# A change to a kernel

A Trainium2 kernel in raw Bass. Each change is traced through the code before it is run; then its result is given, and at the end why.

## The inputs

From the reference program:

~~~python
kernel_name = 'mk_xattn_ffn_d1_seqx_r2_817f7c'
~~~

The reference program's inputs, by name, type and shape:

~~~text
x: float32 [4, 1024, 512]
ctx_1024: float32 [4, 1024, 512]
L0_ffn_W_r: float32 [512, 512]
L0_ffn_W_k: float32 [512, 512]
L0_ffn_W_v: float32 [512, 512]
L0_ffn_mu_r: float32 [512]
L0_ffn_mu_k: float32 [512]
~~~

## The kernel

This version passes the check below. Parts that the changes do not touch are left out, as marked.

~~~python
import concourse.bass as bass
from concourse import mybir
from contextlib import ExitStack
FP32 = mybir.dt.float32
BF16 = mybir.dt.bfloat16
FP16 = mybir.dt.float16
FP8 = mybir.dt.float8e5
FP8E4 = mybir.dt.float8e4
U8 = mybir.dt.uint8
FP32R = mybir.dt.float32r
ALU = mybir.AluOpType
ACT = mybir.ActivationFunctionType
B, N, C = 4, 1024, 512
P = 128
KC = C // P
JT = N // P
SEG, W = P // B, N * B // P
SKEW = 3
LV = SEG // JT
PADR = SKEW * (LV - 1)
ROWS = N + PADR
TB = 64
NT = 1120
NBLK = -(-NT // TB)
LEN = [min(TB, NT - TB * k) for k in range(NBLK)]
RING = 2 * TB
HALF = TB // 2
RAW = 4
RR = 8
BIG = 1e30
GAIN = 2.0**113
INSIDE, BESIDE = 120, 36
SPREAD, DIAG, UP = 2.0**-96, 2.0**-116, 2.0**-100
MAGIC = 12582912.0
NTILE = B * N // P
NIB = N // P
GT = 4
NG = NTILE // GT
FT = 2
FW = FT * P
FG = NTILE // FT
GB = JT // FT
assert NT % 2 == 0 and NT - 3 >= N - 1 + SKEW * (SEG - 1) and NBLK % 2 == 0 and N % TB == 0
MAP_AFTER = {(1, 3): (0, 1), (2, 3): (2,), (3, 3): (3,), (4, 2): (4,), (5, 1): (5,), (5, 3): (6,), (6, 2): (7,),
             (7, 0): (8,), (7, 3): (9,)}
PREP = {10: (7, 6), 11: (5, 4), 12: (3, 2), 13: (1, 0)}
WPREP = {14: range(0, 4), 15: range(4, 8), 16: range(8, 12)}
UC = 2
STAGES = tuple(range(N // P - UC, -1, -UC))
UNITS = [(c, b) for c in STAGES for b in range(B)]
EARLY = len(UNITS) - B
STAGE_BLOCK = [P * c // TB for c in STAGES]
LATER = EARLY - B
UNIT_AT = {STAGE_BLOCK[u // B] - 1 - u % B: u for u in range(LATER)}
UNIT_AT.update({STAGE_BLOCK[u // B] - u % B: u for u in range(LATER + 1, EARLY)})
ENDING = 9
BUILD_AFTER = {0: 1, 2: 2, 6: 3}
EBANK = (2, 3, 6, 7)
def pair(buf, r, lo, hi):
    ring = buf.shape[1]
    r %= ring
    if r == ring - 1:
        return buf[:, ring - 1::-(ring - 1), lo:hi]
    return buf[:, r:r + 2, lo:hi]
def pair_down(buf, r):
    r %= buf.shape[1]
    return buf[:, r:r + 2, W - 1::-1]
def dtw_ffn_kernel(nc, x, ctx_in, w_r, w_k, w_v, mu_r, mu_k, out):
    with ExitStack() as es:
        def sb(name, shape, dt=FP32):
            return es.enter_context(nc.sbuf_tensor(name, shape, dt))
        def sem(name):
            return es.enter_context(nc.semaphore(name))
        d_scr = nc.dram_tensor("d_scratch", (B * ROWS + NT - N, N), FP32, kind="Internal").ap()
        ch_scr = nc.dram_tensor("choice_scratch", (NBLK - 2, P, TB * (W + 1)), BF16, kind="Internal").ap()
        cnt_scr = nc.dram_tensor("count_scratch", (2 * P, NT), FP32, kind="Internal").ap()
        part_scr = nc.dram_tensor("part_scratch", (NIB, P, B, 2, C), FP32R, kind="Internal").ap()
        reg_a = sb("reg_a", [P, KC * B * N])
        with nc.sbuf_tensor("reg_b", [P, 30176], FP32) as reg_b:
            pass
        def operand(name, words):
            return sb(name, [P, words], FP32R)
        with nc.sbuf_tensor("before_halves", [P, 4096], FP32), nc.sbuf_tensor("halves", [P, 8 * C], FP32R) as halves:
            halves = halves.rearrange("p (a q c) -> p a q c", a=4, q=2)
        wT = [operand("w_high_part", 3 * KC * C), operand("w_low_part", 3 * KC * C)]
        slot = [operand("slot0", 4 * UC * C), operand("slot1", 4 * UC * C)]
        xk = [operand("xk_high", KC * FW), operand("xk_low", KC * FW)]
        kact = [operand("kact_high", KC * FW), operand("kact_low", KC * FW)]
        xr = [operand("xr_high", KC * FW), operand("xr_low", KC * FW)]
        sb("above", [P, 30176 - 6 * KC * C - 8 * UC * C - 6 * KC * FW])
        xk, kact, xr = ([t.rearrange("p (k t) -> p k t", k=KC) for t in x] for x in (xk, kact, xr))
        wT = [t.rearrange("p (m k c) -> p m k c", m=3, k=KC) for t in wT]
# ... lines 93 to 101 left out
        magic = sb("magic", [P, 3])
# ... lines 103 to 121 left out
        padm = sb("padm", [P, NT - N], BF16)
# ... lines 123 to 125 left out
        etmp = sb("etmp", [P, 4, C])
        def part(region, at, size, pattern=None, dt=FP32, **dims):
            a = region[:, at:at + size]
            if dt != FP32:
                a = a.bitcast(dt)
            return a.rearrange(pattern, **dims) if pattern else a
        filler = iota1[:, 0:C // 2].bitcast(BF16)
        xnT = part(reg_a, 0, KC * B * N, "p (k t) -> p k t", k=KC)
        acc = part(reg_a, 0, NTILE * C, "p (n c) -> p n c", n=NTILE)
# ... lines 135 to 140 left out
        raw = part(reg_b, 16512, RAW * TB * W // 2, "p (t w) -> p t w", FP16, t=RAW * TB)
        raw_bytes = part(reg_b, 16512, RAW * TB * W // 2, "p (t w z) -> p t w z", FP8, t=RAW * TB, w=W)
        raw_up, raw_leaves = raw_bytes[:, :, :, 0], raw_bytes[:, :, :, 1]
        choice = part(reg_b, 20608, RING * (W + 1) // 2, "p (t w) -> p t w", BF16, t=RING)
# ... lines 145 to 153 left out
        at = 6 * KC * C + 8 * UC * C + 6 * KC * FW
# ... lines 155 to 159 left out
        sig = [etmp[:, 2], etmp[:, 3]]
        sqj = work[:, 0:C]
        dist = work[:, :]
        mix = etmp[:, 0:2, :].rearrange("p a (k t) -> p (a k) t", t=FW)
        ps = [es.enter_context(nc.psum_tensor(f"ps{n}", [P, 512], FP32)) for n in range(8)]
# ... lines 165 to 183 left out
        aa_ready = sem("aa_ready")
        dve_step = sem("dve_step")
        d_in_psum = sem("d_in_psum")
        d_taken = sem("d_taken")
        d_staged = sem("d_staged")
        level_written = [sem(f"level_written{g}") for g in range(JT)]
        level_loaded = [sem(f"level_loaded{g}") for g in range(JT)]
        d_written = [sem(f"d_written{a}") for a in range(4)]
        d_loaded = [sem("d_loaded0"), sem("d_loaded1")]
        late_loaded = sem("late_loaded")
        fwd_block = sem("fwd_block")
        choice_mapped = sem("choice_mapped")
        choice_written = [sem("choice_written0"), sem("choice_written1")]
        choice_loaded = [sem("choice_loaded0"), sem("choice_loaded1")]
        halves_high = sem("halves_high")
        halves_in_psum = sem("halves_in_psum")
        halves_low = sem("halves_low")
        halves_written = [sem(f"halves_written{a}") for a in range(4)]
        w_in_psum = sem("w_in_psum")
        w_high = sem("w_high")
        w_rest = sem("w_rest")
        w_split = sem("w_split")
        bwd_block = sem("bwd_block")
        bwd_half = sem("bwd_half")
        bwd_ending = sem("bwd_ending")
# ... lines 209 to 223 left out
        late_pm_ready = sem("late_pm_ready")
# ... lines 225 to 234 left out
        mix_high = sem("mix_high")
        mix_split = sem("mix_split")
# ... lines 237 to 243 left out
        v_in_psum = sem("v_in_psum")
        rv_ready = sem("rv_ready")
        y_ready = sem("y_ready")
        y_written = sem("y_written")
        x_level = x.rearrange("b (g p) c -> g p b c", p=P)
        x_h = x.rearrange("b (g q p) c -> (b g) p q c", q=GT, p=P)
        out_h = out.rearrange("b (g q p) c -> (b g) p q c", q=FT, p=P)
# ... lines 251 to 253 left out
        TURN_BANK = (4, 5, 7)
        TURN_X = {g: GT * (g + (g > 0)) for g in range(JT)}
        TURN_CTX = {n: GT if n == 0 else GT * (JT + n) for n in range(NIB)}
        JOBS = JT + 2 * B * (NIB - 1)
        def written(n, h, b):
            o = 2 * B * (n - 1) + B * h + b
            return d_written[o % 4], 16 * (o // 4 + 1)
        def skewed(stage, b):
            return bass.AP(cnt_scr.tensor, SEG * b * NT + SKEW * (SEG - 1) + P * STAGES[stage] + 1,
                           [[NT - SKEW, SEG], [P * NT - 1, 2], [1, P * UC]])
        LATE = P + SKEW * SEG // 2
        def rows_needed(k):
            return min((TB * k + LEN[k] - 1) // P, NIB - 1)
        def lanes_from(b, lane, t, lanes, steps):
            q = SEG - 1 - lane
            return bass.AP(d_scr.tensor, (PADR + ROWS * b + t - SKEW * q) * N + W * q,
                           [[SKEW * N - W, lanes], [N, steps], [1, W]])
        block = es.enter_context(nc.Block())
        @block.sync
        def _(sp):
            def load_x(g):
                sp.dma_start(xs[g], x_level[g]).then_inc(x_loaded[g], 16)
            def load_ctx(n):
                if n >= 2:
                    sp.wait_ge(turned_in_psum, TURN_CTX[n - 2] + B)
                    sp.wait_ge(aa_ready, B * (n - 1))
                sp.dma_start(ctxn[n % 2], ctx_h[n]).then_inc(ctx_loaded[n % 2], 16)
            def load_level(g):
                sp.wait_ge(level_written[g], 16)
                for k in range(2):
                    t = max(TB * k, SKEW * LV * g)
                    if t >= TB * (k + 1):
                        continue
                    first = k == 0 or t > TB
                    for b in range(B):
                        lane = SEG - LV * (g + 1)
                        sp.dma_start(dring[SEG * b + lane:SEG * b + lane + LV, k, t - TB * k:TB, 0:W],
                                     lanes_from(b, lane, t, LV, TB * (k + 1) - t))\
                          .then_inc(level_loaded[g] if first else d_loaded[1], 16)
            load_x(0)
            load_ctx(0)
# ... lines 295 to 309 left out
            for k in range(2, NBLK):
# ... lines 311 to 323 left out
                else:
                    for b in range(B):
                        sp.wait_ge(*written(n, 0, b))
                        sp.wait_ge(*written(n, 1, b))
                        sp.dma_start(dring[SEG * b:SEG * b + SEG, k % 2, 0:LEN[k], 0:W],
                                     lanes_from(b, 0, TB * k, SEG, LEN[k])).then_inc(d_loaded[k % 2], 16)
                while at < min(NIB - 1, n + 3):
                    at += 1
# ... lines 332 to 345 left out
            for g in range(NG):
                sp.dma_start(acc[:, GT * g:GT * g + GT], x_h[g]).then_inc(x_again[g], 16)
            def load_choice(k):
                sp.dma_start(choice[:, TB * (k % 2):TB * (k % 2) + TB, :].rearrange("p t w -> p (t w)"), ch_scr[k])\
                  .then_inc(choice_loaded[k % 2], 16)
            sp.wait_ge(choice_written[0], 16 * (NBLK // 2 - 1))
            sp.wait_ge(choice_written[1], 16 * (NBLK // 2 - 1))
            sp.wait_ge(fwd_block, NBLK + 1)
            for k in reversed(range(NBLK)):
                i = NBLK - 1 - k
                sp.wait_ge(bwd_block, i + 1)
                if k >= 2:
                    load_choice(k - 2)
                sp.wait_ge(cnt_rounded, i + 1)
                sp.dma_start(cnt_h[:, :, TB * k:TB * k + LEN[k]], cnt[:, k % 2, :, 0:LEN[k]])\
                  .then_inc(cnt_written[k % 2], 16)
                if k in STAGE_BLOCK:
                    stage = STAGE_BLOCK.index(k)
                    sp.wait_ge(cnt_written[1], 16 * (i // 2 + 1))
                    sp.wait_ge(cnt_written[0], 16 * ((i + 1) // 2))
                    if stage:
                        sp.wait_ge(path_in_psum, stage)
                    for b in range(B if stage < len(STAGES) - 1 else B // 2):
                        sp.dma_start(cun[SEG * b:SEG * b + SEG], skewed(stage, b)).then_inc(cun_loaded, 16)
            for g in range(FG):
                sp.wait_ge(y_ready, FT * (g + 1))
                sp.dma_start(out_h[g], acc[:, FT * g:FT * g + FT]).then_inc(y_written, 16)
            sp.wait_ge(y_written, 16 * FG)
        @block.gpsimd
        def _(pool):
            steps = [0]
            def after(ins):
                steps[0] += 1
                ins.then_inc(pool_chain, 1)
                pool.wait_ge(pool_chain, steps[0])
            after(pool.memset(ident[:, :], 0.0))
            after(pool.affine_select(out=ident[:, :], in_=ident[:, :], compare_op=ALU.not_equal, fill=1.0,
                                     base=0, pattern=[[-1, P]], channel_multiplier=1))
            after(pool.iota(iota1[:, :], pattern=[[1, N]], base=1, channel_multiplier=0,
                            allow_small_or_imprecise_dtypes=True))
            after(pool.memset(tiny[:, :], 1e-34))
            after(pool.memset(one[:, :], 1.0))
            after(pool.tensor_copy(identw[:, :], ident[:, :]))
            after(pool.memset(sel[:, :, :], 1.0))
            after(pool.affine_select(out=sel[:, :, :], in_=sel[:, :, :], compare_op=ALU.is_ge, fill=0.0,
                                     base=0, pattern=[[-3, B], [0, P]], channel_multiplier=1))
            after(pool.affine_select(out=sel[:, :, :], in_=sel[:, :, :], compare_op=ALU.is_ge, fill=0.0,
                                     base=2, pattern=[[3, B], [0, P]], channel_multiplier=-1))
            pool.memset(eps[:, :], 1e-5).then_inc(const_ready, 1)
            after(pool.memset(dring[:, :, :, :], 0.0))
# ... lines 396 to 398 left out
            pool.dma_start(d_scr[B * ROWS:B * ROWS + NT - N].rearrange("i c -> (i c)").rearrange("(p c) -> p c", p=P),
                           dring[:, 0, 0:(NT - N) * N // P // W, 0:W]).then_inc(pad_written, 16)
            after(pool.memset(rrow[:, :, :], BIG))
            for b in range(B):
# ... lines 403 to 421 left out
            for g in range(JT):
# ... lines 423 to 429 left out
                after(pool.tensor_copy(bs[:, a, :, 1], bbr[:, a]))
                after(pool.tensor_tensor(bs[:, a, :, 2], bbr[:, a], bs[:, a, :, 1], ALU.subtract))
                pool.sem_inc(bs_ready, 1)
            pool.wait_ge(turned_in_psum, TURN_X[5] + GT)
            after(pool.memset(part(reg_b, 22720, 2 * pitch), 0.0))
            after(pool.memset(beside[:, :, 1], BESIDE))
            r = NT % RING
            after(pool.memset(ring[:, r, 1:W + 2], GAIN))
            for b in range(B):
                q = ring[SEG * b:SEG * b + SEG, r, W + 1:W + 2]
                after(pool.affine_select(out=q, in_=q, compare_op=ALU.not_equal, fill=-GAIN, base=1 - SEG,
                                         pattern=[[0, 1]], channel_multiplier=1))
            after(pool.memset(choice[:, :, W:W + 1], 0.0))
            pool.sem_inc(zero_ready, 1)
            def load_parts(u):
                c, b = UNITS[u]
                if u >= EARLY + 2:
                    pool.wait_ge(exp_in_psum, JT * (u - EARLY - 1))
                elif u >= 2:
                    pool.wait_ge(early_in_psum, JT * (u - 1))
                pool.dma_start(parts[u % 2], part_scr[c:c + UC, :, b].rearrange("i p q c -> p i q c"))\
                  .then_inc(parts_loaded[u % 2], 16)
            for a in range(4):
                pool.wait_ge(halves_written[a], 16 * NIB)
            pool.wait_ge(fwd_block, NBLK + 1)
            pool.wait_ge(choice_mapped, NBLK - 2)
            load_parts(0)
            load_parts(1)
            for u in range(EARLY):
                if u >= 1:
                    load_parts(u + 1)
                if u % B == B - 1 and u < LATER:
                    pool.wait_ge(cun_loaded, 16 * B * (u // B + 2))
                tile = JT * UNITS[u][1]
                for h in range(2):
                    if u < B:
                        pool.wait_ge(x_again[tile // GT + h], 16)
                    pool.wait_ge(early_taken, JT * u + 4 * h + 4)
                    if u:
                        pool.wait_ge(early_added[h], 16 * u)
                    pool.dma_start(acc[:, tile + 4 * h:tile + 4 * h + 4], estage[h],
                                   accum_op=ALU.add).then_inc(early_added[h], 16)
            load_parts(EARLY + 1)
            def low_mix(g, m, dst):
                for h in range(2):
                    n = 4 * g + 2 * m + h
                    pool.wait_ge(mix_high, n + 1)
                    pool.tensor_tensor(dst[1][:, 2 * h:2 * h + 2], mix[:, 2 * h:2 * h + 2],
                                       dst[0][:, 2 * h:2 * h + 2].bitcast(FP32), ALU.subtract).then_inc(mix_split, 1)
            low_mix(0, 0, xk)
            low_mix(0, 1, xr)
            for g in range(FG):
                for h in range(2):
                    n = 2 * g + h
                    pool.wait_ge(k_high, n + 1)
                    pool.tensor_tensor(kact[1][:, 2 * h:2 * h + 2], krelu[h].rearrange("p (k t) -> p k t", t=FW),
                                       kact[0][:, 2 * h:2 * h + 2].bitcast(FP32), ALU.subtract).then_inc(k_ready, 1)
                if g + 1 < FG:
                    low_mix(g + 1, 0, xk)
                    low_mix(g + 1, 1, xr)
                if g in (2, 6):
                    load_parts(EARLY + 2 + g // 4)
        @block.scalar
        def _(act):
            def first_deviation(g):
                act.wait_ge(stats_ready, g + 1)
                if g >= 4:
                    act.wait_ge(xn_ready, GT * (g - 3))
                act.activation(sd[:, g % 4], mv[:, g % 4, :, 1], ACT.Sqrt, bias=eps[:, 0:1]).then_inc(sd_ready, 1)
            def take_turned(q, dst):
                act.wait_ge(turned_in_psum, q + 1)
                act.activation(dst, ps[TURN_BANK[q % 3]][:, :].rearrange("p (k t) -> p k t", k=KC), ACT.Copy)\
                   .then_inc(turned, 1)
            def row_squares(n):
                act.wait_ge(ctx_loaded[n % 2], 16 * (n // 2 + 1))
                if n >= 2:
                    act.wait_ge(d_taken, JT + 2 * B * (n - 2))
                for b in range(B):
                    if B * n + b:
                        act.wait_ge(aa_ready, B * n + b)
                    act.activation(sqj, ctxn[n % 2][:, b], ACT.Square, accum_out=aa[:, n % 2, b:b + 1])\
                        .then_inc(aa_ready, 1)
            def take_level(g):
                for b in range(B):
                    take_turned(TURN_X[g] + b, xnT[:, :, N * b + P * g:N * b + P * g + P])
            def take_rows(n):
                if n >= 2:
                    act.wait_ge(d_in_psum, JT + 2 * B * (n - 2))
                for b in range(B):
                    take_turned(TURN_CTX[n] + b, ctxT[n % 2][:, :, P * b:P * b + P])
            def column_terms(g):
                act.wait_ge(bbt_in_psum, g + 1)
                act.activation(bbT[:, P * g:P * g + P], ps[6][0:3 * B, 0:P], ACT.Copy, scale=-0.5).then_inc(bbt_ready, 1)
            def level_out(g):
                if g >= 2:
# ... lines 525 to 532 left out
                act.wait_ge(d_taken, g + 1)
                act.activation(dst, dst, ACT.Sqrt, bias=tiny[:, 0:1]).then_inc(d_staged, 1)
                act.wait_ge(d_staged, g + 1)
                act.dma_start(d_h[PADR:PADR + P, :, P * g:P * g + P], dst.rearrange("p (b c) -> p b c", b=B))\
                   .then_inc(level_written[g], 16)
            def distances_out(n, h, b):
                o = 2 * B * (n - 1) + B * h + b
                if o < 4:
                    act.wait_ge(level_written[JT - 2 + o // 2], 16)
                else:
                    act.wait_ge(d_written[o % 4], 16 * (o // 4))
                act.wait_ge(aa_ready, B * (n + 1))
                dst = dstage[:, o % 4]
                act.wait_ge(d_in_psum, JT + o + 1)
                act.activation(dst, ps[(JT + o) % 4][:, :], ACT.Relu, bias=aa[:, n % 2, b:b + 1], scale=-2.0)\
                   .then_inc(d_taken, 1)
                act.wait_ge(d_taken, JT + o + 1)
                act.activation(dst, dst, ACT.Sqrt, bias=tiny[:, 0:1]).then_inc(d_staged, 1)
                act.wait_ge(d_staged, JT + o + 1)
                act.dma_start(d_h[PADR + P * n:PADR + P * n + P, b, C * h:C * h + C], dst)\
                   .then_inc(d_written[o % 4], 16)
            def map_choices(k):
                act.wait_ge(fwd_block, k + 2)
                if k >= 2:
                    act.wait_ge(choice_written[k % 2], 16 * (k // 2))
                act.activation(choice[:, TB * (k % 2):TB * (k % 2) + LEN[k], 0:W],
                               raw[:, TB * (k % RAW):TB * (k % RAW) + LEN[k], :], ACT.Relu, bias=magic[:, 2:3],
                               scale=SPREAD).then_inc(choice_mapped, 1)
                if k < NBLK - 2:
                    act.wait_ge(choice_mapped, k + 1)
                    act.dma_start(ch_scr[k], choice[:, TB * (k % 2):TB * (k % 2) + TB, :]
                                  .rearrange("p t w -> p (t w)")).then_inc(choice_written[k % 2], 16)
            act.wait_ge(const_ready, 1)
            act.activation(minus[:, :], ident[:, :], ACT.Copy, scale=-1.0).then_inc(minus_ready, 1)
            first_deviation(0)
            first_deviation(1)
            take_level(0)
            first_deviation(2)
            take_rows(0)
# ... lines 572 to 595 left out
            def split_rows(c):
# ... lines 597 to 599 left out
                for b in range(B):
                    if q >= B:
                        act.wait_ge(halves_written[b], 16 * (q // B))
                    act.activation(halves[:, b, 0], ctxn[c % 2][:, b], ACT.Copy).then_inc(halves_high, 1)
                for b in range(B):
                    act.wait_ge(halves_in_psum, q + b + 1)
                    act.activation(halves[:, b, 1], ps[6 + b % 2][:, :], ACT.Copy).then_inc(halves_low, 1)
                    act.wait_ge(halves_low, q + b + 1)
                    act.dma_start(part_scr[c, :, b].bitcast(FP32), halves[:, b].bitcast(FP32)).then_inc(halves_written[b], 16)
            def split_weights(n):
                at = (slice(None), n // KC, slice(None), slice(P * (n % KC), P * (n % KC) + P))
                bank = ps[6 + n % 2][:, :].rearrange("p (k t) -> p k t", k=KC)
                act.wait_ge(w_in_psum, n + 1)
                act.activation(wT[0][at], bank, ACT.Copy).then_inc(w_high, 1)
                act.wait_ge(w_rest, n + 1)
                act.activation(wT[1][at], bank, ACT.Copy).then_inc(w_split, 1)
            for k in range(10, NBLK):
                for c in PREP.get(k, ()):
# ... lines 618 to 625 left out
            def after(ins):
                steps[0] += 1
                ins.then_inc(dist_step, 1)
                act.wait_ge(dist_step, steps[0])
            def path_part(u, i, step):
                b = u % B
                if step == 0:
                    after(act.activation(dist, iota1[:, :], ACT.Abs, bias=path[:, 0, i, b:b + 1], scale=2.0))
                elif step == 1:
                    after(act.activation(dist, dist, ACT.Relu, bias=path[:, 1, i, b:b + 1]))
                else:
                    act.activation(pm[u % 2][:, i], dist, ACT.Relu, bias=one[:, 0:1], scale=-1.0).then_inc(pm_ready, 1)
                    act.wait_ge(pm_ready, UC * u + i + 1)
            def take_early(u, m):
                q = JT * u + m
                if u and m % 4 == 0:
                    act.wait_ge(early_added[m // 4], 16 * u)
                act.wait_ge(early_in_psum, q + 1)
                act.activation(estage[m // 4][:, m % 4], ps[EBANK[m % 4]][:, :], ACT.Copy).then_inc(early_taken, 1)
            for k in reversed(range(NBLK)):
# ... lines 646 to 652 left out
                m = n if k else HALF
                act.activation(hist[:, k % 2, 0:m], ring_bytes[:, at:at + m, 1:W + 1], ACT.Copy).then_inc(hist_ready, 1)
                u = UNIT_AT.get(k)
                more = u is not None and u % B < B - 1
# ... lines 657 to 664 left out
                act.activation(cmid[:, :, 0:n], ps[k % 2][:, 0:2 * n].rearrange("p (t q) -> p q t", q=2), ACT.Identity,
                               bias=magic[:, 0:1], scale=1.0 / INSIDE).then_inc(cnt_taken, 1)
                if i >= 2:
                    act.wait_ge(cnt_written[k % 2], 16 * (i // 2))
# ... lines 669 to 691 left out
            for a in range(2):
                act.wait_ge(cnt_written[a], 16 * (NBLK // 2))
            act.wait_ge(path_in_psum, len(STAGES) - 1)
            for b in range(B // 2, B):
                act.dma_start(cun[SEG * b:SEG * b + SEG], skewed(len(STAGES) - 1, b)).then_inc(cun_loaded, 16)
            def deviation(g):
                act.wait_ge(stats2_ready, g + 1)
                if g >= 2:
                    act.wait_ge(xn2_ready, FT * (g - 1))
                act.activation(sd[:, g % 4, 0:FT], mv[:, g % 4, 0:FT, 1], ACT.Sqrt, bias=eps[:, 0:1])\
                    .then_inc(sd2_ready, 1)
            def take_transposes(g):
                act.wait_ge(border_ready, g + 1)
                for n in range(FT * g, FT * g + FT):
                    act.wait_ge(t2_in_psum, n + 1)
                    act.activation(xT[:, :, 1 + P * (n % FT):1 + P * (n % FT) + P],
                                   ps[2 + n % 2][:, :].rearrange("p (k t) -> p k t", k=KC), ACT.Copy)\
                       .then_inc(t2_ready, 1)
            def high_mix(g, m, dst):
                if g:
                    act.wait_ge(r_in_psum if m else k_in_psum, FT * g)
                for h in range(2):
                    n = 4 * g + 2 * m + h
                    act.wait_ge(mix_ready, 2 * (n + 1))
                    act.activation(dst[0][:, 2 * h:2 * h + 2], mix[:, 2 * h:2 * h + 2], ACT.Copy).then_inc(mix_high, 1)
            def sigmoid(n):
                act.wait_ge(r_in_psum, n + 1)
                if n >= 2:
                    act.wait_ge(y_ready, n - 1)
                act.activation(sig[n % 2], ps[6][:, :], ACT.Sigmoid).then_inc(sig_ready, 1)
            deviation(0)
            take_transposes(0)
# ... lines 724 to 726 left out
            for g in range(FG):
                for h in range(2):
                    n = 2 * g + h
                    act.wait_ge(k_in_psum, n + 1)
                    if g:
                        act.wait_ge(k_ready, n - 1)
                    act.activation(krelu[h], ps[4 + h][:, :], ACT.Relu).then_inc(k_relu_done, 1)
                    act.wait_ge(k_relu_done, n + 1)
                    act.activation(krelu[h], krelu[h], ACT.Square).then_inc(k_squared, 1)
                    act.wait_ge(k_squared, n + 1)
                    if g:
                        act.wait_ge(v_in_psum, FT * g)
                    act.activation(kact[0][:, 2 * h:2 * h + 2], krelu[h].rearrange("p (k t) -> p k t", t=FW), ACT.Copy)\
                       .then_inc(k_high, 1)
# ... lines 741 to 750 left out
        def _(pe):
            def busy(n, bank):
                for _ in range(n):
                    pe.matmul(ps[bank][:, :], identw[:, :], filler, start=True, stop=True)
            def turn(q, src):
                if q >= 3:
                    pe.wait_ge(turned, q - 2)
                for k in range(KC):
                    last = pe.transpose(ps[TURN_BANK[q % 3]][:, P * k:P * k + P], src[:, P * k:P * k + P], ident[:, :])
                last.then_inc(turned_in_psum, 1)
            def turn_level(g, tiles):
                for b in tiles:
                    pe.wait_ge(xn_ready, GT * g + b + 1)
                    turn(TURN_X[g] + b, xs[g][:, b])
            def turn_rows(n):
                pe.wait_ge(ctx_loaded[n % 2], 16 * (n // 2 + 1))
                for b in range(B):
                    turn(TURN_CTX[n] + b, ctxn[n % 2][:, b])
            def level_terms(g):
                pe.wait_ge(bs_ready, g + 1)
                if g:
                    pe.wait_ge(bbt_ready, g)
                pe.matmul(ps[6][0:3 * B, 0:P], bs[:, g % 2].rearrange("p b j -> p (b j)"), identw[:, :], start=True, stop=True)\
                  .then_inc(bbt_in_psum, 1)
# ... lines 775 to 788 left out
            def distances(n, h, b):
                q = JT + 2 * B * (n - 1) + B * h + b
                pe.wait_ge(d_taken, q - 3)
                for k in range(KC):
                    pe.matmul(ps[q % 4][:, :], ctxT[n % 2][:, k, P * b:P * b + P],
                              xnT[:, k, N * b + C * h:N * b + C * h + C], start=(k == 0), stop=False)
                pe.matmul(ps[q % 4][:, :], sel[:, b, :], bbT[:, C * h:C * h + C], start=False, stop=True)\
                  .then_inc(d_in_psum, 1)
# ... lines 797 to 843 left out
            def row_counts(stage):
                pe.wait_ge(cun_loaded, 16 * B * (stage + 1))
                if stage:
                    pe.wait_ge(dist_step, 4 * B * (stage - 1) * UC // 2 + stage)
                for q in range(2):
                    for i in range(UC):
# ... lines 850 to 857 left out
            def early_expand(u):
                c, b = UNITS[u]
                pe.wait_ge(pm_ready, UC * (u + 1))
                pe.wait_ge(parts_loaded[u % 2], 16 * (u // 2 + 1))
                for m in range(JT):
# ... lines 863 to 873 left out
            for k in reversed(range(NBLK)):
# ... lines 875 to 877 left out
                for lo, hi in ((0, n),) if k else ((HALF, TB), (0, HALF)):
# ... lines 879 to 887 left out
                    for j in range(W):
                        cells = hist[:, k % 2, lo:hi, j].unsqueeze(2).broadcast_to([P, hi - lo, 2])
                        last = pe.matmul(sums, identb[:, :], cells, start=False, stop=(j == W - 1))
                last.then_inc(cnt_in_psum, 1)
# ... lines 892 to 897 left out
            busy(16, 5)
            row_counts(len(STAGES) - 1)
            busy(8, 5)
            def expand(g):
                b = g // GB
                u = EARLY + b
                pe.wait_ge(parts_loaded[u % 2], 16 * (u // 2 + 1))
                for n in range(FT * g, FT * g + FT):
                    if n >= 2:
                        pe.wait_ge(xmid_ready, n - 1)
                    j = P * (n % JT)
                    for i in range(UC):
                        pe.wait_ge(late_pm_ready, UC * (b + (n >= 2 * FT)) + i + 1)
                        for h in range(2):
                            last = pe.matmul(ps[n % 2][:, :], pm[u % 2][:, i, j:j + P], parts[u % 2][:, i, h],
                                             start=(i == 0 and h == 0), stop=(i == UC - 1 and h == 1))
                    last.then_inc(exp_in_psum, 1)
            def transposes(g):
                for n in range(FT * g, FT * g + FT):
                    pe.wait_ge(xn2_ready, n + 1)
                    if n >= 2:
                        pe.wait_ge(t2_ready, n - 1)
                    for k in range(KC):
                        last = pe.transpose(ps[2 + n % 2][:, P * k:P * k + P], xn2[:, n % FT, P * k:P * k + P],
                                            ident[:, :])
                    last.then_inc(t2_in_psum, 1)
            def product(dst, a, at_a, b, at_b):
                terms = [(i, j, c) for c in range(KC) for i, j in ((0, 0), (0, 1), (1, 0))]
                for i, j, c in terms:
                    last = pe.matmul(dst, a[i][at_a(c)], b[j][at_b(c)], start=((i, j, c) == terms[0]),
                                     stop=((i, j, c) == terms[-1]))
                return last
            every = slice(None)
            pe.wait_ge(cnt_rounded, NBLK)
            pe.wait_ge(early_taken, JT * EARLY)
            pe.wait_ge(path_ready, 1)
# ... lines 934 to 939 left out
            for g in range(FG):
                pe.wait_ge(mix_split, 4 * g + 2)
                for h in range(2):
                    if g:
                        pe.wait_ge(k_relu_done, 2 * (g - 1) + h + 1)
                    for q in range(2):
                        m = P * (2 * h + q)
                        last = product(ps[4 + h][:, FW * q:FW * q + FW], wT, lambda c: (every, 1, c, slice(m, m + P)),
                                       xk, lambda c: (every, c))
                    last.then_inc(k_in_psum, 1)
                if g + 1 < FG:
                    transposes(g + 1)
                if g + 2 < FG:
                    expand(g + 2)
                pe.wait_ge(mix_split, 4 * g + 4)
                for n in range(FT * g, FT * g + FT):
                    t = P * (n % FT)
                    if n:
                        pe.wait_ge(sig_ready, n)
                    product(ps[6][:, :], xr, lambda c: (every, c, slice(t, t + P)),
                            wT, lambda c: (every, 0, c)).then_inc(r_in_psum, 1)
                    pe.wait_ge(k_ready, 2 * (g + 1))
                    if n:
                        pe.wait_ge(rv_ready, n)
                    product(ps[7][:, :], kact, lambda c: (every, c, slice(t, t + P)),
                            wT, lambda c: (every, 2, c)).then_inc(v_in_psum, 1)
        @block.vector
        def _(dve):
            steps = [0]
            def after(ins):
                steps[0] += 1
                ins.then_inc(dve_step, 1)
                dve.wait_ge(dve_step, steps[0])
            def stats(src, g, tiles, ready):
                for q in range(tiles):
                    last = dve.bn_stats(stat[:, q], src[:, q])
                after(last)
                for q in range(tiles):
                    last = dve.bn_aggr(mv[:, g % 4, q], stat[:, q])
                after(last)
                dve.sem_inc(ready, 1)
            def normalise(dst, src, g, tiles, sd_sem, ready):
                dve.wait_ge(sd_sem, g + 1)
                after(dve.reciprocal(rstd[:, g % 4, 0:tiles], sd[:, g % 4, 0:tiles]))
                for q in range(tiles):
                    dve.tensor_scalar(dst[:, q], src[:, q], mv[:, g % 4, q, 0:1], rstd[:, g % 4, q:q + 1],
                                      ALU.subtract, ALU.mult).then_inc(ready, 1)
            def split_squares(g):
                a = g % 2
                col = bb[:, GT * g:GT * g + GT]
                after(dve.tensor_tensor(bbq[:, a], rstd[:, g % 4], rstd[:, g % 4], ALU.mult))
                dve.scalar_tensor_tensor(col, mv[:, g % 4, :, 1], float(C), bbq[:, a], ALU.mult, ALU.mult)\
                   .then_inc(bb_ready, 1)
# ... lines 993 to 1001 left out
            dve.wait_ge(mu_loaded, 32)
            after(dve.tensor_scalar(omu[:, :, :], mu[:, :, :], -1.0, 1.0, ALU.mult, ALU.add))
            dve.wait_ge(zero_ready, 1)
            dve.sem_clear(dve_step)
            for t in range(NT):
                r = t % RR
                k = t // TB
                if t % (SKEW * LV) == 0 and t // (SKEW * LV) < JT:
                    dve.wait_ge(level_loaded[t // (SKEW * LV)], 16 * B)
                if t == TB:
                    dve.wait_ge(d_loaded[1], 16 * B * -(-TB // (SKEW * LV)))
                elif t % TB == 0 and k >= 2:
                    dve.wait_ge(d_loaded[k % 2], 16 * B * (k // 2 + (k % 2 * -(-TB // (SKEW * LV)) or 1)))
                if t == LATE:
                    dve.wait_ge(late_loaded, 16 * B)
                if t:
                    dve.wait_ge(dve_step, 4 * t - 1)
                if t % TB == 2 and k >= RAW:
                    dve.wait_ge(choice_mapped, k - RAW + 1)
                if t % TB == 3:
                    dve.sem_inc(fwd_block, 1)
                dve.tensor_tensor(mrow[:, r, 0:W], rrow[:, (r - 1) % RR, 1:W + 1], rrow[:, (r - 1) % RR, 0:W],
                                  ALU.min).then_inc(dve_step, 1)
                dve.stream_shuffle(rrow[:, (r + 2) % RR, 0:1], rrow[:, (r - 1) % RR, W + 1:W + 2],
                                   list(range(1, SEG)) + [0]).then_inc(dve_step, 1)
                dve.wait_ge(dve_step, 4 * t + 1)
                dve.tensor_tensor_scan(rrow[:, r, 1:W + 2], mrow[:, r, :], dring[:, k % 2, t % TB, :],
                                       rrow[:, r, 0:1], ALU.min, ALU.add).then_inc(dve_step, 1)
                if t % 2 == 0:
                    dve.tensor_tensor(pair_down(raw_up, t - 2), pair(rrow, r - 3, 1, W + 1),
                                      pair(rrow, r - 3, 0, W), ALU.is_lt, saturate=False).then_inc(dve_step, 1)
                else:
                    dve.tensor_tensor(pair_down(raw_leaves, t - 3), pair(mrow, r - 3, 0, W),
                                      pair(rrow, r - 3, 0, W), ALU.is_le, saturate=False).then_inc(dve_step, 1)
            dve.wait_ge(dve_step, 4 * NT)
            dve.sem_inc(fwd_block, 1)
            dve.sem_clear(dve_step)
            for a in range(2):
                k = NBLK - 2 + a
                rows = choice[:, TB * a:TB * a + LEN[k], 0:W]
                dve.wait_ge(choice_mapped, k + 1)
                dve.tensor_tensor(rows, rows, padm[:, TB * a:TB * a + LEN[k]].unsqueeze(2).broadcast_to([P, LEN[k], W]),
                                  ALU.max).then_inc(dve_step, 1)
            dve.wait_ge(dve_step, 2)
            dve.wait_ge(zero_ready, 2)
            dve.sem_clear(dve_step)
            for t in reversed(range(NT)):
                k, i = t // TB, NT - 1 - t
                if i:
                    dve.wait_ge(dve_step, 2 * i - 1)
                if i and t % TB == TB - 1:
                    if k < NBLK - 2:
                        dve.wait_ge(choice_loaded[k % 2], 16 * ((NBLK - 1 - k) // 2))
                    dve.sem_inc(bwd_block, 1)
                if t == HALF - 1:
                    dve.sem_inc(bwd_half, 1)
                if t == ENDING:
                    dve.sem_inc(bwd_ending, 1)
                if t % TB == TB - 1 and k < NBLK - 2:
                    dve.wait_ge(hist_ready, NBLK - 2 - k)
                dve.tensor_tensor_scan(ring_out[:, t % RING, 1:W + 2], choice[:, t % RING, :],
                                       ring[:, (t + 1) % RING, 1:W + 2], ring[:, (t + 1) % RING, 0:1],
                                       ALU.max, ALU.mult).then_inc(dve_step, 1)
                dve.stream_shuffle(ring[:, (t - 1) % RING, 0:1], ring[:, (t + 1) % RING, W + 1:W + 2],
                                   [SEG - 1] + list(range(SEG - 1))).then_inc(dve_step, 1)
            dve.wait_ge(dve_step, 2 * NT)
            dve.sem_inc(bwd_block, 1)
            dve.sem_clear(dve_step)
            steps[0] = 0
            dve.wait_ge(path_in_psum, len(STAGES))
            dve.wait_ge(pm_ready, UC * EARLY)
            after(dve.tensor_copy(path[:, :, :, :],
                                  ps[4][:, 0:2 * UC * B].rearrange("p (q i b) -> p q i b", q=2, i=UC)))
            dve.sem_inc(path_ready, 1)
            built = [0]
            def build(b, lo, hi):
                if b < 2:
                    dve.wait_ge(early_in_psum, JT * (EARLY + b - 1))
                else:
                    dve.wait_ge(exp_in_psum, JT * (b - 1))
                for i in range(UC):
                    if built[0]:
                        dve.wait_ge(late_pm_ready, built[0])
                    built[0] += 1
                    after(dve.tensor_scalar(tpre[:, lo:hi], iota1[:, lo:hi], path[:, 1, i, b:b + 1], None, ALU.is_ge))
                    dve.scalar_tensor_tensor(pm[(EARLY + b) % 2][:, i, lo:hi], iota1[:, lo:hi], path[:, 0, i, b:b + 1],
                                             tpre[:, lo:hi], ALU.is_le, ALU.mult).then_inc(late_pm_ready, 1)
            def mid(g):
                if g % GB == 0:
                    for h in range(2):
                        dve.wait_ge(early_added[h], 16 * (EARLY - B + g // GB + 1))
                for n in range(FT * g, FT * g + FT):
                    dve.wait_ge(exp_in_psum, n + 1)
                    dve.tensor_tensor(acc[:, n], acc[:, n], ps[n % 2][:, :], ALU.add)\
                       .then_inc(xmid_ready, 1)
                dve.wait_ge(xmid_ready, FT * (g + 1))
                stats(acc[:, FT * g:FT * g + FT], g, FT, stats2_ready)
            def mid_norm(g):
                if g == 0:
                    for h in range(2):
                        dve.wait_ge(early_added[h], 16 * EARLY)
                if g:
                    dve.wait_ge(t2_in_psum, FT * g)
                normalise(xn2, acc[:, FT * g:FT * g + FT], g, FT, sd2_ready, xn2_ready)
            def border(g):
                if g % GB == 0:
                    after(dve.memset(xT[:, :, 0:1], 0.0))
                else:
                    after(dve.tensor_copy(xT[:, :, 0:1], xT[:, :, FW:FW + 1]))
                dve.sem_inc(border_ready, 1)
            def token_shift(g, k):
                m = 1 - k
                dve.wait_ge(t2_ready, FT * (g + 1))
                if 2 * g + k:
                    dve.wait_ge(mix_split, 4 * g + 2 * k)
                for c in range(KC):
                    dve.tensor_scalar(mix[:, c], xT[:, c, 0:FW], omu[:, m, c:c + 1], None, ALU.mult)\
                       .then_inc(mix_half, 1)
                for c in range(KC):
                    dve.wait_ge(mix_half, KC * (2 * g + k) + c + 1)
                    dve.scalar_tensor_tensor(mix[:, c], xT[:, c, 1:FW + 1], mu[:, m, c:c + 1], mix[:, c],
                                             ALU.mult, ALU.add).then_inc(mix_ready, 1)
                dve.wait_ge(mix_ready, KC * (2 * g + k + 1))
            def output(n):
                dve.wait_ge(sig_ready, n + 1)
                dve.wait_ge(v_in_psum, n + 1)
                dve.tensor_tensor(sig[n % 2], ps[7][:, :], sig[n % 2], ALU.mult).then_inc(rv_ready, 1)
                dve.wait_ge(rv_ready, n + 1)
                dve.tensor_tensor(acc[:, n], acc[:, n], sig[n % 2], ALU.add).then_inc(y_ready, 1)
            build(0, 0, 2 * FW)
            mid(0)
            mid_norm(0)
            border(0)
            token_shift(0, 0)
            token_shift(0, 1)
            border(1)
            mid(1)
            mid_norm(1)
            build(0, 2 * FW, N)
            for g in range(FG):
                if g + 1 < FG:
                    token_shift(g + 1, 0)
                if g + 2 < FG:
                    mid(g + 2)
                output(FT * g)
                if g + 2 < FG:
                    mid_norm(g + 2)
                if g + 1 < FG:
                    token_shift(g + 1, 1)
                if g + 2 < FG:
                    border(g + 2)
                output(FT * g + 1)
                if g in BUILD_AFTER:
                    build(BUILD_AFTER[g], 0, N)
_INS = ["x", "ctx_1024", "L0_ffn_W_r", "L0_ffn_W_k", "L0_ffn_W_v", "L0_ffn_mu_r", "L0_ffn_mu_k"]
def kernel(**inputs):
# ... lines 1158 to 1163 left out
    for name in _INS:
        a = _np.ascontiguousarray(inputs[name])
        arrays[f"in_{name}"] = a
        args.append(nc.dram_tensor(f"in_{name}", a.shape, _mybir.dt.from_np(a.dtype), kind="ExternalInput").ap())
    out = nc.dram_tensor("out_y", (4, 1024, 512), _mybir.dt.float32, kind="ExternalOutput").ap()
# ... lines 1169 to 1171 left out
~~~

## The check

Each version is built for the chip and then run in the instruction-level simulator with its race detector on. The run must end, and the outputs must be finite and agree with the reference within bounds. A version can fail by a data race, a semaphore race, a deadlock, NaN or inf, wrong values, a read of memory that it has not written, or a refusal by the build. The simulator fills memory that was never written with NaN and refuses most reads of bytes that still belong to an earlier tile.

## Change 1, to the kernel above

~~~diff
--- before.py
+++ after.py
@@ -25,6 +25,7 @@
 LEN = [min(TB, NT - TB * k) for k in range(NBLK)]
 RING = 2 * TB
 HALF = TB // 2
+TIP = 8
 RAW = 4
 RR = 8
 BIG = 1e30
@@ -193,6 +194,9 @@
         late_loaded = sem("late_loaded")
         fwd_block = sem("fwd_block")
         choice_mapped = sem("choice_mapped")
+        fwd_tip = sem("fwd_tip")
+        tip_below = sem("tip_below")
+        padded = sem("padded")
         choice_written = [sem("choice_written0"), sem("choice_written1")]
         choice_loaded = [sem("choice_loaded0"), sem("choice_loaded1")]
         halves_high = sem("halves_high")
@@ -367,10 +371,14 @@
                         sp.wait_ge(path_in_psum, stage)
                     for b in range(B if stage < len(STAGES) - 1 else B // 2):
                         sp.dma_start(cun[SEG * b:SEG * b + SEG], skewed(stage, b)).then_inc(cun_loaded, 16)
-            for g in range(FG):
+            for g in range(FG - 1):
                 sp.wait_ge(y_ready, FT * (g + 1))
                 sp.dma_start(out_h[g], acc[:, FT * g:FT * g + FT]).then_inc(y_written, 16)
-            sp.wait_ge(y_written, 16 * FG)
+            for q, lo, hi in ((0, 0, C), (1, 0, C // 2), (1, C // 2, C)):
+                n = NTILE - FT + q
+                sp.wait_ge(y_ready, n + 1 + (lo > 0))
+                sp.dma_start(out_h[FG - 1, :, q, lo:hi], acc[:, n, lo:hi]).then_inc(y_written, 16)
+            sp.wait_ge(y_written, 16 * (FG + 2))
         @block.gpsimd
         def _(pool):
             steps = [0]
@@ -449,6 +457,11 @@
                     pool.wait_ge(early_in_psum, JT * (u - 1))
                 pool.dma_start(parts[u % 2], part_scr[c:c + UC, :, b].rearrange("i p q c -> p i q c"))\
                   .then_inc(parts_loaded[u % 2], 16)
+            pool.wait_ge(choice_mapped, NBLK - 1)
+            for b in range(B):
+                q = choice[SEG * b:SEG * b + SEG, 0:TB, 0:W]
+                pool.affine_select(out=q, in_=q, compare_op=ALU.is_ge, fill=UP, base=SKEW * (SEG - 1) - 1,
+                                   pattern=[[-1, TB], [0, W]], channel_multiplier=-SKEW).then_inc(padded, 1)
             for a in range(4):
                 pool.wait_ge(halves_written[a], 16 * NIB)
             pool.wait_ge(fwd_block, NBLK + 1)
@@ -470,13 +483,13 @@
                     pool.dma_start(acc[:, tile + 4 * h:tile + 4 * h + 4], estage[h],
                                    accum_op=ALU.add).then_inc(early_added[h], 16)
             load_parts(EARLY + 1)
-            def low_mix(g, m, dst):
-                for h in range(2):
+            def low_mix(g, m, dst, halves=range(2)):
+                for h in halves:
                     n = 4 * g + 2 * m + h
                     pool.wait_ge(mix_high, n + 1)
                     pool.tensor_tensor(dst[1][:, 2 * h:2 * h + 2], mix[:, 2 * h:2 * h + 2],
                                        dst[0][:, 2 * h:2 * h + 2].bitcast(FP32), ALU.subtract).then_inc(mix_split, 1)
-            low_mix(0, 0, xk)
+            low_mix(0, 0, xk, range(1))
             low_mix(0, 1, xr)
             for g in range(FG):
                 for h in range(2):
@@ -552,11 +565,18 @@
                 act.dma_start(d_h[PADR + P * n:PADR + P * n + P, b, C * h:C * h + C], dst)\
                    .then_inc(d_written[o % 4], 16)
             def map_choices(k):
+                lo = 0
+                if k == NBLK - 1:
+                    lo = LEN[k] - TIP
+                    act.wait_ge(fwd_tip, 1)
+                    act.activation(choice[:, TB * (k % 2):TB * (k % 2) + lo, 0:W],
+                                   raw[:, TB * (k % RAW):TB * (k % RAW) + lo, :], ACT.Relu, bias=magic[:, 2:3],
+                                   scale=SPREAD).then_inc(tip_below, 1)
                 act.wait_ge(fwd_block, k + 2)
                 if k >= 2:
                     act.wait_ge(choice_written[k % 2], 16 * (k // 2))
-                act.activation(choice[:, TB * (k % 2):TB * (k % 2) + LEN[k], 0:W],
-                               raw[:, TB * (k % RAW):TB * (k % RAW) + LEN[k], :], ACT.Relu, bias=magic[:, 2:3],
+                act.activation(choice[:, TB * (k % 2) + lo:TB * (k % 2) + LEN[k], 0:W],
+                               raw[:, TB * (k % RAW) + lo:TB * (k % RAW) + LEN[k], :], ACT.Relu, bias=magic[:, 2:3],
                                scale=SPREAD).then_inc(choice_mapped, 1)
                 if k < NBLK - 2:
                     act.wait_ge(choice_mapped, k + 1)
@@ -907,7 +927,7 @@
                         pe.wait_ge(xmid_ready, n - 1)
                     j = P * (n % JT)
                     for i in range(UC):
-                        pe.wait_ge(late_pm_ready, UC * (b + (n >= 2 * FT)) + i + 1)
+                        pe.wait_ge(late_pm_ready, UC * (b + (n >= FT) + (n >= 2 * FT)) + i + 1)
                         for h in range(2):
                             last = pe.matmul(ps[n % 2][:, :], pm[u % 2][:, i, j:j + P], parts[u % 2][:, i, h],
                                              start=(i == 0 and h == 0), stop=(i == UC - 1 and h == 1))
@@ -961,8 +981,9 @@
                     pe.wait_ge(k_ready, 2 * (g + 1))
                     if n:
                         pe.wait_ge(rv_ready, n)
-                    product(ps[7][:, :], kact, lambda c: (every, c, slice(t, t + P)),
-                            wT, lambda c: (every, 2, c)).then_inc(v_in_psum, 1)
+                    for lo, hi in ((0, C),) if n < NTILE - 1 else ((0, C // 2), (C // 2, C)):
+                        product(ps[7][:, lo:hi], kact, lambda c: (every, c, slice(t, t + P)),
+                                wT, lambda c: (every, 2, c, slice(lo, hi))).then_inc(v_in_psum, 1)
         @block.vector
         def _(dve):
             steps = [0]
@@ -1020,6 +1041,8 @@
                     dve.wait_ge(choice_mapped, k - RAW + 1)
                 if t % TB == 3:
                     dve.sem_inc(fwd_block, 1)
+                if t == NT - TIP + 3:
+                    dve.sem_inc(fwd_tip, 1)
                 dve.tensor_tensor(mrow[:, r, 0:W], rrow[:, (r - 1) % RR, 1:W + 1], rrow[:, (r - 1) % RR, 0:W],
                                   ALU.min).then_inc(dve_step, 1)
                 dve.stream_shuffle(rrow[:, (r + 2) % RR, 0:1], rrow[:, (r - 1) % RR, W + 1:W + 2],
@@ -1036,11 +1059,14 @@
             dve.wait_ge(dve_step, 4 * NT)
             dve.sem_inc(fwd_block, 1)
             dve.sem_clear(dve_step)
-            for a in range(2):
-                k = NBLK - 2 + a
-                rows = choice[:, TB * a:TB * a + LEN[k], 0:W]
-                dve.wait_ge(choice_mapped, k + 1)
-                dve.tensor_tensor(rows, rows, padm[:, TB * a:TB * a + LEN[k]].unsqueeze(2).broadcast_to([P, LEN[k], W]),
+            at = TB * ((NBLK - 1) % 2)
+            for lo, hi in ((0, LEN[-1] - TIP), (LEN[-1] - TIP, LEN[-1])):
+                rows = choice[:, at + lo:at + hi, 0:W]
+                if lo:
+                    dve.wait_ge(choice_mapped, NBLK)
+                else:
+                    dve.wait_ge(tip_below, 1)
+                dve.tensor_tensor(rows, rows, padm[:, TB + lo:TB + hi].unsqueeze(2).broadcast_to([P, hi - lo, W]),
                                   ALU.max).then_inc(dve_step, 1)
             dve.wait_ge(dve_step, 2)
             dve.wait_ge(zero_ready, 2)
@@ -1057,6 +1083,8 @@
                     dve.sem_inc(bwd_half, 1)
                 if t == ENDING:
                     dve.sem_inc(bwd_ending, 1)
+                if t == TB * (NBLK - 1) - 1:
+                    dve.wait_ge(padded, B)
                 if t % TB == TB - 1 and k < NBLK - 2:
                     dve.wait_ge(hist_ready, NBLK - 2 - k)
                 dve.tensor_tensor_scan(ring_out[:, t % RING, 1:W + 2], choice[:, t % RING, :],
@@ -1124,15 +1152,19 @@
                 dve.wait_ge(mix_ready, KC * (2 * g + k + 1))
             def output(n):
                 dve.wait_ge(sig_ready, n + 1)
-                dve.wait_ge(v_in_psum, n + 1)
-                dve.tensor_tensor(sig[n % 2], ps[7][:, :], sig[n % 2], ALU.mult).then_inc(rv_ready, 1)
-                dve.wait_ge(rv_ready, n + 1)
-                dve.tensor_tensor(acc[:, n], acc[:, n], sig[n % 2], ALU.add).then_inc(y_ready, 1)
-            build(0, 0, 2 * FW)
+                for q, (lo, hi) in enumerate(((0, C),) if n < NTILE - 1 else ((0, C // 2), (C // 2, C))):
+                    dve.wait_ge(v_in_psum, n + q + 1)
+                    dve.tensor_tensor(sig[n % 2][:, lo:hi], ps[7][:, lo:hi], sig[n % 2][:, lo:hi], ALU.mult).then_inc(rv_ready, 1)
+                    dve.wait_ge(rv_ready, n + q + 1)
+                    dve.tensor_tensor(acc[:, n, lo:hi], acc[:, n, lo:hi], sig[n % 2][:, lo:hi], ALU.add).then_inc(y_ready, 1)
+            build(0, 0, FW)
             mid(0)
             mid_norm(0)
             border(0)
+            build(0, FW, 2 * FW)
             token_shift(0, 0)
+            dve.wait_ge(mix_high, 2)
+            dve.tensor_tensor(xk[1][:, 2:4], mix[:, 2:4], xk[0][:, 2:4].bitcast(FP32), ALU.subtract).then_inc(mix_split, 1)
             token_shift(0, 1)
             border(1)
             mid(1)
~~~

### Trace

1. The hunks in order.
- `TIP = 8` is new. The semaphores `fwd_tip`, `tip_below` and `padded` are new.
- SP output: groups 0..14 go out as before. The last group goes as three DMAs, and the final wait becomes `16 * (FG + 2)`.
- Pool: four `affine_select` calls on `choice` rows 0..63 replace part of the DVE padding.
- Pool `low_mix(0, 0, xk, range(1))` drops one half, which DVE takes over with a subtract that increments `mix_split`.
- ACT `map_choices(17)` is split into rows 0..23 (`tip_below`) and rows 24..31 (`choice_mapped`).
- PE `expand` has a new `late_pm_ready` count. The last product into `ps[7]` is done in two column halves.
- DVE: `fwd_tip` increment, padding split by tip, wait on `padded`, `output` in halves for n = 31, `build(0, ...)` in three pieces.

2. Constants. SEG = 32, W = 32, NT = 1120, NBLK = 18, LEN[17] = 32, LEN[16] = 64, RING = 128, NTILE = 32, FT = 2, FG = 16, FW = 256. Block 17 lives in `choice` rows 64..95 and raw rows 64..95. Block 16 lives in `choice` rows 0..63.

3. Is raw complete for the early part? It needs rows 1088..1111. The up bytes of rows 1110 and 1111 are written at t = 1112, and their leaves at t = 1113 (rows t-3 and t-2). `fwd_tip` is incremented at t = 1115, after `dve.wait_ge(dve_step, 4 * t - 1)` = 4459. The fourth instruction of step 1113 makes 4456, so it is complete. Later steps write rows from 1112 up. The raw side is ordered.

4. Is `choice` slot 1 free when the early ACTIVATE writes it? Block 15 used the same rows 64..127: `map_choices(15)` ends with `act.dma_start(ch_scr[k], choice[:, TB * (k % 2):...` incrementing `choice_written[1]`. That DMA reads rows 64..127.
- The old code for k = 17 first waited `act.wait_ge(choice_written[k % 2], 16 * (k // 2))`, that is `choice_written[1] >= 128`, which is reached by blocks 1, 3, ..., 15.
- The new code runs `act.wait_ge(fwd_tip, 1)` and then writes rows 64..87. The wait for 128 comes only afterwards.
- `map_choices(16)` waits on `choice_written[0]`, the other slot. `fwd_tip` comes from DVE, whose forward loop waits on `level_loaded`, `d_loaded`, `late_loaded`, `choice_mapped` and its own steps, none of which carries block 15's DMA completion. SP waits on `choice_written` only after its forward loads.
- Issue order on ACT does not help. The Trainium skill's page on DMA says the completion semaphore is the ordering a kernel author has. A few lines of the loop around `PREP` are left out and are not guessed at. On the printed lines this is an unordered write over bytes a DMA reads, likely separated in time by about 88 DVE steps but ordered by nothing.

5. DVE padding of block 17. The parts read padm columns 64..87 and 88..95 of 96, in bounds. The first waits `tip_below` 1 and the second waits `choice_mapped` 18. Two increments meet `dve.wait_ge(dve_step, 2)`.

6. Pool padding of block 16. It waits `choice_mapped` 17, so block 16 is mapped. The condition 92 - t - 3·lane >= 0 keeps the value. Lane 31 keeps none: 92 - 93 = -1 at t = 0. Lane 0 is padded only from t = 93. The pad starts where 1024 + t - 3(31 - lane) >= 1024, which is the same boundary. Fill is UP rather than max. The bias line is not printed, but with a diagonal of 2^-116 an up code gives about 60/1024·2^-96 = 0.94·2^-100, below UP, so max gives UP too. DVE waits `padded` 4 at t = 1087, the first backward step of block 16. Four increments match. This closes.

7. `late_pm_ready`. Builds now give 2, 4 and 6 for b = 0. For n = 0, 1 the wait is 1, 2; for n = 2, 3 it is 3, 4; for n >= 4 it is 5, 6. For b = 1 the wait starts at 2·3 + 1 = 7. DVE performs the FW..2·FW build before `mid(1)`, and `mid(0)` needs only tiles 0 and 1 with columns below 256. No cycle arises.

8. `mix_split`. Pool gives one increment (n = 0) and DVE one after `mix_high` 2. Could Pool's n = 2 increment stand in for DVE's? It needs `mix_high` 3, hence `token_shift(0, 1)`, which waits `mix_split` 2 first. So 2 always means both. The DVE operands are the same SBUF slices and dtypes Pool used, all 128 partitions. This holds.

9. The last product. For n = 31 PE runs `for lo, hi in ... ((0, C // 2), (C // 2, C))`, each `product(ps[7][:, lo:hi], ...)` incrementing `v_in_psum`. After the first half the value is 32. PE goes straight to the second half, 12 matmuls into `ps[7][:, 256:512]`, with no wait between halves.
- DVE for n = 31, q = 0 waits `v_in_psum` 32, then reads `ps[7][:, 0:256]` as tensor input. The two are concurrent by design.
- `ps[7]` is [P, 512] FP32, exactly one 2 KiB bank, and both accesses span all four quadrants. The Trainium skill's PSUM page states that a TensorE write and a VectorE read on one bank and quadrant at once collide even at disjoint columns, with an error and wrong read data.
- Does any wait close it? `pe.wait_ge(rv_ready, n)` is 31, passed before the first half, and the DVE read waits 32, not 33. `sig_ready` 32 depends on `r_in_psum` 32, issued before both halves, so it gives no order behind the second half. If sigmoid is finished, the read begins while PE is in the second half. Nothing orders these accesses.

10. Has-written bits: the second half's start clears the bank's bits, but the first half is already complete and is not accumulated further. Values there are safe apart from the collision.

11. The output DMAs. n = 30: `y_ready` 31. n = 31 low half: `y_ready` 32. High half: `y_ready` 33. DVE gives 31 + 2 = 33 increments. Completions are 15 + 3 = 18 = FG + 2. `rv_ready` waits are 32 and 33, matching.

12. Weighing. Counts, shapes and operands are consistent, so neither a hang nor a build refusal is expected. Two places lack an order: the `tip_below` ACTIVATE over block 15's outgoing DMA in `choice`, met first, and the `ps[7]` bank shared between PE's second half and DVE's read of the first. The second is a bank conflict designed to overlap. Either one is a data race, and the forecast is that the race detector reports one of them.

Verdict before the run: it fails with a data race (chance of passing: 6 in 100).

### Result

The version failed with a data race.

~~~text
RaceCondition: Single-core race (core 0)
WRITE(reg_b) without proper synchronization with prior op READ(reg_b) that updates choice_written1 to 128, but this WRITE only waited on choice_written1 >= 112. The prior op is SDMA packets on HWDGE queue of Activation (qActDynamicHW) engines 0,1,2,3,4,5,6,7,8,9,10,11,12,13,14,15 (#111 on engine 0).
Prior Instruction I-2140 : ACT DMACopy wait:S[choice_mapped]>=16 out=[dt.bfloat16@choice_scratch_set+4055040:[[2112, 128], [1, 2112]]] in=[dt.bfloat16@reg_b_set+43328:[[60352, 128], [1, 2112]]] queue=qActDynamicHW mode=Copy oob_is_err=True cce_op=AluOpType.bypass single_packet=False ant_dge_precooked=True  update:S[choice_written1]+=16
Current Instruction I-2161 : ACT Activation wait:S[fwd_tip]>=1 out=[dt.bfloat16@reg_b_set+43328:[[60352, 128], [33, 24], [1, 32]]] in=[dt.float16@reg_b_set+35072:[[60352, 128], [1, 768]], dt.float32@magic_set+2:[[3, 128], [1, 1]], 0.00000000000000000000000000001262177448353619, 0] func=ActivationFunctionType.Relu  update:S[tip_below]++1
~~~

## Trying a fix

Step 4 found this: the `tip_below` ACTIVATE (I-2161) writes `reg_b` before the wait for `choice_written1` at 128, against I-2140's read. The wait must precede both ACTIVATEs. Step 9's shared bank also needs curing: `ps[5]` is free for the last half, because `k_ready` 32 follows its Relu.

~~~diff
--- before.py
+++ after.py
@@ -567,4 +567,6 @@
             def map_choices(k):
                 lo = 0
+                if k >= 2:
+                    act.wait_ge(choice_written[k % 2], 16 * (k // 2))
                 if k == NBLK - 1:
                     lo = LEN[k] - TIP
@@ -574,6 +576,4 @@
                                    scale=SPREAD).then_inc(tip_below, 1)
                 act.wait_ge(fwd_block, k + 2)
-                if k >= 2:
-                    act.wait_ge(choice_written[k % 2], 16 * (k // 2))
                 act.activation(choice[:, TB * (k % 2) + lo:TB * (k % 2) + LEN[k], 0:W],
                                raw[:, TB * (k % RAW) + lo:TB * (k % RAW) + LEN[k], :], ACT.Relu, bias=magic[:, 2:3],
@@ -983,5 +983,5 @@
                         pe.wait_ge(rv_ready, n)
                     for lo, hi in ((0, C),) if n < NTILE - 1 else ((0, C // 2), (C // 2, C)):
-                        product(ps[7][:, lo:hi], kact, lambda c: (every, c, slice(t, t + P)),
+                        product(ps[5 if lo else 7][:, lo:hi], kact, lambda c: (every, c, slice(t, t + P)),
                                 wT, lambda c: (every, 2, c, slice(lo, hi))).then_inc(v_in_psum, 1)
         @block.vector
@@ -1155,5 +1155,5 @@
                 for q, (lo, hi) in enumerate(((0, C),) if n < NTILE - 1 else ((0, C // 2), (C // 2, C))):
                     dve.wait_ge(v_in_psum, n + q + 1)
-                    dve.tensor_tensor(sig[n % 2][:, lo:hi], ps[7][:, lo:hi], sig[n % 2][:, lo:hi], ALU.mult).then_inc(rv_ready, 1)
+                    dve.tensor_tensor(sig[n % 2][:, lo:hi], ps[5 if lo else 7][:, lo:hi], sig[n % 2][:, lo:hi], ALU.mult).then_inc(rv_ready, 1)
                     dve.wait_ge(rv_ready, n + q + 1)
                     dve.tensor_tensor(acc[:, n, lo:hi], acc[:, n, lo:hi], sig[n % 2][:, lo:hi], ALU.add).then_inc(y_ready, 1)
~~~

The early ACTIVATE now starts only after block 15's DMA has fully completed, and that DMA was issued earlier by ACT, so no cycle arises. The last column half has a bank that nothing else uses by then, and every semaphore count stays as it was. The remaining risk is a second fault hidden by the first, for instance in the Pool padding or the shared `mix_split` count; both close on the printed lines, so a pass is likely. Chance of passing: 86 in 100.

The patched version passed the check.

The run confirms that no race is reported any more; the patched version was not run on a chip. The patch cures the fault and gives up no overlap the change wanted. For k = 17 alone the wait could as well stand directly ahead of the `tip_below` ACTIVATE; the other blocks still need theirs. The bank hunk was not tested alone, so it is not proven. "both close on the printed lines" is too strong: the Pool padding rests partly on a bias whose line is left out.

## Why change 1 failed

The rule comes from the message and from the Trainium skill's DMA page: the full completion count, not issue order on the queue, shows that a DMA is finished with its bytes. Before the change the wait stood ahead of the only ACTIVATE of k = 17. On a chip a late DMA could store block 17's choices in block 15's scratch. The distance in DVE steps makes that unlikely but rules nothing out; not run.

The trace in hindsight. The forecast was right. Step 4 decided it; the message's 112 also settles its reservation about the left-out lines around `PREP`. Step 6 rests partly on the bias value and on the contents of `padm`, neither of which is printed, so its claim that `UP` equals the old maximum is a guess, which the passing run does not test by itself. Step 9's second fault, PE writing `ps[7]` columns 256..511 while DVE reads 0..255, is not named by the message, and no run shows it. The patched version does not have it: the second half goes to `ps[5]`, in both the product and `output`. By the rule that step 9 cites, the two accesses collide on a chip, even at disjoint columns, if they meet; not run.

To carry over. When an instruction is split so that a first part runs earlier, check that every wait guarding the bytes which the first part overwrites, above all the completion count of a DMA still reading them, stands ahead of the first part. When one PSUM tile is handed over in column halves, check that the halves lie in different banks, or that a wait keeps one engine's write of the bank apart from the other engine's read.
